# A change to a kernel

A Trainium2 kernel in Tile for eight cores. Each change is traced through the code before it is run; then its result is given, and at the end why.

## The inputs

From the reference program:

~~~python
kernel_name = 'mk_conv_attn_hybrid_d2_conv_nchw128_f0c822'
~~~

The reference program's inputs, by name, type and shape, before any split over the cores:

~~~text
x: bfloat16 [8, 128, 48, 48]
L0_conv_Wq: bfloat16 [128, 128]
L0_conv_bq: bfloat16 [128]
L0_conv_Wk: bfloat16 [128, 128]
L0_conv_bk: bfloat16 [128]
L0_conv_Wv: bfloat16 [128, 128]
L0_conv_bv: bfloat16 [128]
L0_conv_se_w1: bfloat16 [8, 128]
L0_conv_se_w2: bfloat16 [128, 8]
L0_conv_gamma: bfloat16 [1]
L1_ffn_router_w: bfloat16 [128, 8]
L1_ffn_router_b: bfloat16 [8]
L1_ffn_expert_w: bfloat16 [8, 128, 128]
L1_ffn_expert_b: bfloat16 [8, 128]
~~~

## The kernel

This version passes the check below.

~~~python
from contextlib import ExitStack
from concourse import mybir, bass, masks
F32 = mybir.dt.float32
BF = mybir.dt.bfloat16
U32 = mybir.dt.uint32
ALU = mybir.AluOpType
ACT = mybir.ActivationFunctionType
N = 2304
C = 128
NB = N // 128
E = 8
L1_CHUNKS = [3] * 6
L2_CHUNKS = [3, 3, 3, 2, 2, 2, 2, 1]
MAXB = 3
LOOKAHEAD = 2
def input_shard_spec():
    return {"x": (("core_a", "core_b", "hbm"), None, None, None)}
def spans(sizes):
    res, s = [], 0
    for n in sizes:
        res.append((s, n))
        s += n
    return res
def kernel(tc, ins, outs):
    nc = tc.nc
    out = outs[0]
    with ExitStack() as st:
        const = st.enter_context(tc.sbuf_pool(name="const", bufs=1))
        small = st.enter_context(tc.sbuf_pool(name="small", bufs=4))
        work = st.enter_context(tc.sbuf_pool(name="work", bufs=3))
        ywpool = st.enter_context(tc.sbuf_pool(name="yw", bufs=7))
        ppool = st.enter_context(tc.sbuf_pool(name="pp", bufs=8))
        ps_s = st.enter_context(tc.psum_pool(name="ps_s", bufs=3))
        ps_av = st.enter_context(tc.psum_pool(name="ps_av", bufs=2))
        ps_m = st.enter_context(tc.psum_pool(name="ps_m", bufs=3))
        def misc(shape, dt=F32):
            return ps_m.tile(shape, dt, name="misc", tag="misc")
        def load(name, shape, src, eng=None, dt=BF):
            tl = const.tile(shape, dt, name=name)
            (eng or nc.sync).dma_start(out=tl[:], in_=src)
            return tl
        x_sb = const.tile([C, N], BF, name="x_sb")
        xv = ins["x"].rearrange("b c h w -> (b c) (h w)")
        for k in range(6):
            nc.sync.dma_start(out=x_sb[:, k * 384:(k + 1) * 384], in_=xv[:, k * 384:(k + 1) * 384])
        warm = const.tile([C, 1], F32, name="warm")
        nc.vector.memset(warm[:], 0.0)
        nc.scalar.activation(warm[:], warm[:], ACT.Exp)
        blank = const.tile([C, 512], BF, name="blank")
        nc.vector.memset(blank[:], 0.0)
        def keep_warm(n, cols):
            wp = misc([C, 512])
            for _ in range(n):
                nc.tensor.matmul(wp[:, 0:cols], lhsT=blank[:, 0:128], rhs=blank[:, 0:cols], start=True, stop=True)
        wq = load("wq", [C, C], ins["L0_conv_Wq"][:, :])
        wk = load("wk", [C, C], ins["L0_conv_Wk"][:, :])
        bq = load("bq", [C, 1], ins["L0_conv_bq"][:].unsqueeze(1))
        wv = load("wv", [C, C], ins["L0_conv_Wv"][:, :])
        gam = load("gam", [C, 1], ins["L0_conv_gamma"][:].unsqueeze(0).to_broadcast([C, 1]))
        bv = load("bv", [C, 1], ins["L0_conv_bv"][:].unsqueeze(1))
        w1 = load("w1", [8, C], ins["L0_conv_se_w1"][:, :])
        w2 = load("w2", [C, 8], ins["L0_conv_se_w2"][:, :])
        rw = load("rw", [C, E], ins["L1_ffn_router_w"][:, :])
        rb = load("rb", [C, E], ins["L1_ffn_router_b"][:].unsqueeze(0).to_broadcast([C, E]))
        we = load("we", [C, E, C], ins["L1_ffn_expert_w"][:, :, :].rearrange("e d c -> d e c"))
        eb = const.tile([C, C], BF, name="eb")
        nc.gpsimd.memset(eb[:], 0.0)
        nc.sync.dma_start(out=eb[0:E, :], in_=ins["L1_ffn_expert_b"][:, :])
        gTs = const.tile([C, 3, 384], BF, name="gTs")
        gmat = const.tile([C, C], F32, name="gmat")
        nc.gpsimd.memset(gmat[:], 1.0 / 6.0)
        g3 = gmat[:].rearrange("p (q r) -> p q r", r=4)
        nc.gpsimd.affine_select(out=g3, in_=g3, pattern=[[-4, 32], [0, 4]], compare_op=ALU.is_ge, fill=0.0,
                                base=0, channel_multiplier=1)
        nc.gpsimd.affine_select(out=g3, in_=g3, pattern=[[4, 32], [0, 4]], compare_op=ALU.is_ge, fill=0.0,
                                base=3, channel_multiplier=-1)
        gmat2 = const.tile([C, C], F32, name="gmat2")
        nc.gpsimd.tensor_scalar(gmat2[:], gmat[:], 1.0 / 1536.0, None, op0=ALU.mult)
        epsc = const.tile([C, 3], F32, name="epsc")
        nc.gpsimd.memset(epsc[:], 0.0)
        nc.gpsimd.memset(epsc[:, 1:2], 1.5e-5)
        mhalf = const.tile([C, MAXB], F32, name="mhalf")
        nc.gpsimd.memset(mhalf[:], -0.5)
        ident = const.tile([C, C], BF, name="ident")
        masks.make_identity(nc, ident[:])
        identf = const.tile([C, C], F32, name="identf")
        nc.gpsimd.tensor_copy(identf[:], ident[:])
        iota8 = const.tile([C, E], U32, name="iota8")
        nc.gpsimd.iota(iota8[:], pattern=[[1, E]], base=0, channel_multiplier=0)
        v = const.tile([C, NB, 130], BF, name="v")
        nc.gpsimd.memset(v[:, :, 128:129], 1.0)
        s = const.tile([C, NB, 130], BF, name="s")
        nc.gpsimd.memset(s[:, :, 128:129], 1.0)
        stats = const.tile([C, 4, 6], F32, name="stats")
        for q, k in enumerate((0, 1, 4, 5)):
            nc.vector.bn_stats(stats[:, q, :], x_sb[:, k * 384:(k + 1) * 384])
        asum = const.tile([C, 2, 3], F32, name="asum")
        scrap = const.tile([C, 4, 384], BF, name="scrap")
        for q, k in enumerate((2, 3)):
            xs = x_sb[:, k * 384:(k + 1) * 384]
            nc.scalar.activation(scrap[:, 2 * q, :], xs, ACT.Identity, accum_out=asum[:, q, 0:1])
            nc.scalar.activation(scrap[:, 2 * q + 1, :], xs, ACT.Square, accum_out=asum[:, q, 1:2])
            nc.vector.tensor_scalar_mul(asum[:, q, 2:3], asum[:, q, 0:1], -1.0)
        mv = const.tile([C, 3], F32, name="mv")
        nc.vector.bn_aggr(mv[:, 0:2], stats[:].rearrange("p a b -> p (a b)"))
        nc.vector.scalar_tensor_tensor(mv[:, 1:2], mv[:, 0:1], mv[:, 0:1], mv[:, 1:2], op0=ALU.mult, op1=ALU.add)
        nc.vector.tensor_scalar_mul(mv[:, 2:3], mv[:, 0:1], -1.0)
        gps = misc([C, 3])
        def group_stats():
            nc.tensor.matmul(gps[:], lhsT=gmat[:], rhs=epsc[:], start=True, stop=False)
            for q in range(2):
                nc.tensor.matmul(gps[:], lhsT=gmat2[:], rhs=asum[:, q, :], start=False, stop=False)
            nc.tensor.matmul(gps[:], lhsT=gmat[:], rhs=mv[:], start=False, stop=True)
        aps = misc([C, C])
        at = const.tile([C, C], BF, name="at")
        ab = const.tile([C, 1], F32, name="ab")
        wvt = const.tile([C, C], BF, name="wvt")
        gst = const.tile([C, 3], F32, name="gst")
        ve = const.tile([C, 1], F32, name="ve")
        rstd = const.tile([C, 1], F32, name="rstd")
        xn = const.tile([C, N], BF, name="xn")
        def xn_chunk(k):
            sl = slice(k * 384, (k + 1) * 384)
            nc.vector.tensor_scalar(xn[:, sl], x_sb[:, sl], gst[:, 0:1], rstd[:, 0:1],
                                    op0=ALU.subtract, op1=ALU.mult)
        def fold_weights():
            nc.tensor.matmul(aps[:], lhsT=wq[:], rhs=wk[:], start=True, stop=True)
            nc.scalar.copy(at[:], aps[:])
            abps = misc([C, 1])
            nc.tensor.matmul(abps[:], lhsT=wk[:], rhs=bq[:], start=True, stop=True)
            nc.scalar.copy(ab[:], abps[:])
        def fold_values():
            wvps = misc([C, C], BF)
            nc.tensor.transpose(wvps[:], wv[:], ident[:])
            nc.vector.tensor_scalar_mul(wvt[:], wvps[:], gam[:, 0:1])
        g = const.tile([C, N], BF, name="g")
        def g_chunk(k):
            sl = slice(k * 384, (k + 1) * 384)
            gp = misc([C, 384])
            nc.tensor.matmul(gp[:], lhsT=at[:], rhs=xn[:, sl], start=True, stop=True)
            if k == 0:
                nc.scalar.activation(g[:, sl], gp[:], ACT.Identity, bias=ab[:, 0:1])
            else:
                nc.vector.tensor_scalar_add(g[:, sl], gp[:], ab[:, 0:1])
        def v_chunk(k):
            vp = misc([C, 3, C])
            for b in range(3):
                j = k * 3 + b
                nc.tensor.matmul(vp[:, b, :], lhsT=xn[:, j * 128:(j + 1) * 128], rhs=wvt[:], start=True, stop=True)
            nc.vector.tensor_copy(v[:, k * 3:(k + 1) * 3, 0:128], vp[:])
        xr = const.tile([C, N], F32, name="xr")
        xrt = const.tile([C, NB, C], F32, name="xrt")
        w1t = const.tile([C, 8], F32, name="w1t")
        w2t = const.tile([8, C], F32, name="w2t")
        ym = const.tile([C, 1], F32, name="ym")
        h1 = const.tile([8, 1], F32, name="h1")
        yr = const.tile([C, 1], F32, name="yr")
        alpha = const.tile([C, 1], F32, name="alpha")
        beta = const.tile([C, 1], F32, name="beta")
        def se_weights():
            w1ps = misc([C, 8], BF)
            nc.tensor.transpose(w1ps[:], w1[:], ident[0:8, 0:8])
            nc.vector.tensor_copy(w1t[:], w1ps[:])
            w2ps = misc([8, C], BF)
            nc.tensor.transpose(w2ps[:], w2[:], ident[:])
            nc.vector.tensor_copy(w2t[:], w2ps[:])
            nc.vector.tensor_add(ym[:], asum[:, 0, 0:1], asum[:, 1, 0:1])
            nc.vector.tensor_scalar(ym[:], ym[:], 1.0 / 2304.0, gst[:, 0:1], op0=ALU.mult, op1=ALU.subtract)
            nc.vector.scalar_tensor_tensor(ym[:], mv[:, 0:1], 2.0 / 3.0, ym[:], op0=ALU.mult, op1=ALU.add)
            nc.vector.tensor_mul(ym[:], ym[:], rstd[:])
        def se_hidden():
            h1p = misc([8, 1])
            nc.tensor.matmul(h1p[:], lhsT=w1t[:], rhs=ym[:], start=True, stop=True)
            nc.vector.tensor_scalar_max(h1[:], h1p[:], 0.0)
        def se_gate():
            h2p = misc([C, 1])
            nc.tensor.matmul(h2p[:], lhsT=w2t[:], rhs=h1[:], start=True, stop=True)
            ysig = const.tile([C, 1], F32, name="ysig")
            nc.scalar.activation(ysig[:], h2p[:], ACT.Tanh, scale=0.5)
            nc.vector.tensor_scalar(ysig[:], ysig[:], 0.5, 0.5, op0=ALU.mult, op1=ALU.add)
            nc.vector.tensor_mul(yr[:], ysig[:], rstd[:])
            nc.vector.tensor_scalar_add(alpha[:], yr[:], 1.0)
            gbv = const.tile([C, 1], F32, name="gbv")
            nc.vector.tensor_mul(gbv[:], gam[:], bv[:])
            nc.vector.scalar_tensor_tensor(beta[:], yr[:], gst[:, 2:3], gbv[:], op0=ALU.mult, op1=ALU.add)
            for k in range(6):
                sl = slice(k * 384, (k + 1) * 384)
                nc.gpsimd.tensor_scalar(xr[:, sl], x_sb[:, sl], alpha[:, 0:1], beta[:, 0:1],
                                        op0=ALU.mult, op1=ALU.add)
            nc.gpsimd.tensor_scalar(we[:], we[:], 0.5, None, op0=ALU.mult)
            nc.gpsimd.tensor_scalar(eb[0:E, :], eb[0:E, :], 0.5, None, op0=ALU.mult)
        def xr_chunk(k):
            xp = misc([C, 3, C])
            for b in range(3):
                j = k * 3 + b
                nc.tensor.transpose(xp[:, b, :], xr[:, j * 128:(j + 1) * 128], identf[:])
            nc.vector.tensor_copy(xrt[:, k * 3:(k + 1) * 3, :], xp[:])
        def norm_rows(src, b0, nb):
            mvb = small.tile([C, MAXB, 2], F32, name="mvb", tag="mvb")
            for b in range(nb):
                s6 = small.tile([C, 6], F32, name="s6", tag="s6")
                nc.vector.bn_stats(s6[:], src[:, b0 + b, :])
                nc.vector.bn_aggr(mvb[:, b, :], s6[:])
            ve_ = small.tile([C, MAXB], F32, name="ve_", tag="ve_")
            nc.vector.tensor_scalar_add(ve_[:, 0:nb], mvb[:, 0:nb, 1], 1e-5)
            rs = small.tile([C, MAXB], F32, name="rs", tag="rs")
            nc.gpsimd.tensor_tensor(rs[:, 0:nb], ve_[:, 0:nb], mhalf[:, 0:nb], op=ALU.pow)
            return mvb, rs
        t = const.tile([C, NB, C], F32, name="t")
        sT = const.tile([C, N], BF, name="sT")
        t2 = const.tile([C, NB, C], F32, name="t2")
        every = const.tile([C, 8, N], BF, name="every")
        rlall = const.tile([C, NB], F32, name="rlall")
        varall = const.tile([C, NB], F32, name="varall")
        nc.gpsimd.memset(gTs[:], 0.0)
        ones = const.tile([C, 1], BF, name="ones")
        nc.gpsimd.memset(ones[:], 1.0)
        seen = const.tile([1, 8], F32, name="seen")
        mine = const.tile([1, 1], F32, name="mine")
        def pick_experts(hT, gates, nb):
            lp = misc([C, MAXB, E])
            for b in range(nb):
                nc.tensor.matmul(lp[:, b, :], lhsT=hT[:, b * 128:(b + 1) * 128], rhs=rw[:], start=True, stop=True)
            lg = small.tile([C, MAXB, E], F32, name="lg", tag="lg")
            nc.vector.tensor_add(lg[:, 0:nb], lp[:, 0:nb], rb[:].unsqueeze(1).to_broadcast([C, nb, E]))
            top = small.tile([C, MAXB, 8], F32, name="top", tag="top")
            idx = small.tile([C, MAXB, 8], U32, name="idx", tag="idx")
            for b in range(nb):
                nc.vector.max(top[:, b, :], lg[:, b, :])
            dd = small.tile([C, MAXB], F32, name="dd", tag="dd")
            nc.vector.tensor_sub(dd[:, 0:nb], top[:, 0:nb, 0], top[:, 0:nb, 1])
            th = small.tile([C, 2 * MAXB], F32, name="th", tag="th")
            nc.scalar.activation(th[:, 0:nb], dd[:, 0:nb], ACT.Tanh, scale=0.5)
            nc.scalar.activation(th[:, nb:2 * nb], dd[:, 0:nb], ACT.Tanh, scale=-0.5)
            for b in range(nb):
                nc.vector.max_index(idx[:, b, :], top[:, b, :], lg[:, b, :])
            eq = small.tile([C, 2 * MAXB, E], F32, name="eq", tag="eq")
            eqv = eq[:, 0:2 * nb]
            nc.vector.tensor_tensor(eqv.rearrange("p (r b) e -> p r b e", r=2),
                                    iota8[:].unsqueeze(1).unsqueeze(1).to_broadcast([C, 2, nb, E]),
                                    idx[:, 0:nb, 0:2].rearrange("p b r -> p r b").unsqueeze(3).to_broadcast([C, 2, nb, E]),
                                    op=ALU.is_equal)
            nc.vector.scalar_tensor_tensor(eqv, th[:, 0:2 * nb].unsqueeze(2).to_broadcast([C, 2 * nb, E]), 1.0, eqv,
                                           op0=ALU.add, op1=ALU.mult)
            g32 = small.tile([C, MAXB, E], F32, name="g32", tag="g32")
            nc.vector.tensor_add(g32[:, 0:nb], eq[:, 0:nb], eq[:, nb:2 * nb])
            nc.vector.tensor_copy(gates[:, 0:nb], g32[:, 0:nb])
            return g32
        def gather_to_out(cc, recv, part, sl):
            inc = cc.remote_dma_broadcast_einops(every[:, :, sl], part, remote_sem=recv, repeat="R p f -> S p R f")
            cc.wait_inc(recv, inc, acquire=[every[:, :, sl]])
            nc.sync.dma_start(out=out.rearrange("r c h w -> c r (h w)")[:, :, sl], in_=every[:, :, sl])
        def guard_count():
            ok = const.tile([C, NB], F32, name="ok")
            okb = const.tile([C, NB], BF, name="okb")
            nc.vector.tensor_scalar(ok[:], rlall[:], 1e-25, None, op0=ALU.is_ge)
            nc.vector.scalar_tensor_tensor(ok[:], rlall[:], 1e25, ok[:], op0=ALU.is_le, op1=ALU.mult)
            nc.vector.scalar_tensor_tensor(okb[:], varall[:], 2e-5, ok[:], op0=ALU.is_ge, op1=ALU.mult)
            fl = misc([1, NB])
            nc.tensor.matmul(fl[:], lhsT=ones[:], rhs=okb[:], start=True, stop=True)
            nc.vector.reduce_sum(mine[:], fl[:], axis=mybir.AxisListType.X)
        def guard_share():
            recv = cc.sems[len(L2_CHUNKS)]
            inc = cc.remote_dma_broadcast_einops(seen[:].unsqueeze(2), mine[:], remote_sem=recv,
                                                 repeat="R p f -> S p R f")
            cc.wait_inc(recv, inc, acquire=[seen[:]])
        def guard_flag():
            tot = const.tile([1, 1], F32, name="tot")
            nc.vector.reduce_sum(tot[:], seen[:], axis=mybir.AxisListType.X)
            bad = const.tile([1, 1], mybir.dt.int32, name="bad")
            nc.vector.tensor_scalar(bad[:], tot[:], 8.0 * N - 0.5, None, op0=ALU.is_lt)
            state["bad"] = bad
        def recompute():
            def attend(ib, queries, keys, vals):
                row, prow = xr, x_sb
                for k in range(6):
                    sp = ps_s.tile([C, 512], F32, name="sp", tag="sp")
                    nc.tensor.matmul(sp[:, 0:384], lhsT=queries[:, bass.ds(ib * 128, 128)], rhs=keys[:, k * 384:(k + 1) * 384],
                                     start=True, stop=True)
                    nc.vector.tensor_copy(row[:, k * 384:(k + 1) * 384], sp[:, 0:384])
                neg = small.tile([C, 1], F32, name="neg", tag="neg")
                nc.vector.reduce_max(neg[:], row[:], axis=mybir.AxisListType.X)
                nc.vector.tensor_scalar_mul(neg[:], neg[:], -1.0)
                nc.scalar.activation(prow[:], row[:], ACT.Exp, bias=neg[:, 0:1])
                av = ps_av.tile([C, MAXB, 129], F32, name="av", tag="av")
                for k in range(6):
                    tp = misc([C, 384], BF)
                    for b in range(3):
                        j = k * 3 + b
                        nc.tensor.transpose(tp[:, b * 128:(b + 1) * 128], prow[:, j * 128:(j + 1) * 128], ident[:])
                    pt = ppool.tile([C, 512], BF, name="p", tag="p")
                    nc.vector.tensor_copy(pt[:, 0:384], tp[:])
                    for b in range(3):
                        j = k * 3 + b
                        nc.tensor.matmul(av[:, 0, :], lhsT=pt[:, b * 128:(b + 1) * 128], rhs=vals[:, j, 0:129],
                                         start=(j == 0), stop=(j == NB - 1))
                rl = small.tile([C, MAXB], F32, name="rl", tag="rl")
                nc.vector.reciprocal(rl[:, 0:1], av[:, 0, 128:129])
                return av, rl
            def normed_transpose(src, dst, dst_t):
                mvb, rs = norm_rows(src, 0, 1)
                nc.vector.tensor_scalar(dst, src[:, 0, :], mvb[:, 0, 0:1], rs[:, 0:1], op0=ALU.subtract, op1=ALU.mult)
                tp = misc([C, 384], BF)
                nc.tensor.transpose(tp[:, 0:128], dst, ident[:])
                nc.vector.tensor_copy(dst_t, tp[:, 0:128])
            tb = const.tile([C, 1, C], F32, name="tb")
            sb = const.tile([C, C], BF, name="sb")
            with tc.For_i(0, NB) as ib:
                av, rl = attend(ib, g, xn, v)
                nc.vector.scalar_tensor_tensor(tb[:, 0, :], av[:, 0, 0:128], rl[:, 0:1],
                                               xrt[:, bass.ds(ib, 1), :].rearrange("p a c -> p (a c)"),
                                               op0=ALU.mult, op1=ALU.add)
                nc.vector.tensor_copy(t[:, bass.ds(ib, 1), :], tb[:])
                normed_transpose(tb, sb[:], sT[:, bass.ds(ib * 128, 128)])
                nc.vector.tensor_copy(s[:, bass.ds(ib, 1), 0:128], sb[:].unsqueeze(1))
            with tc.For_i(0, NB) as ib:
                av, rl = attend(ib, sT, sT, s)
                nc.vector.scalar_tensor_tensor(tb[:, 0, :], av[:, 0, 0:128], rl[:, 0:1],
                                               t[:, bass.ds(ib, 1), :].rearrange("p a c -> p (a c)"),
                                               op0=ALU.mult, op1=ALU.add)
                hT = work.tile([C, 384], BF, name="hT", tag="hT")
                normed_transpose(tb, sb[:], hT[:, 0:128])
                gates = small.tile([C, MAXB, E], BF, name="gates", tag="gates")
                g32 = pick_experts(hT, gates, 1)
                gtp = misc([E, 384], BF)
                nc.tensor.transpose(gtp[:, 0:128], gates[:, 0, :], ident[:])
                gT = gTs[:, 0, :]
                nc.scalar.copy(gT[0:E, 0:128], gtp[:, 0:128])
                yw = ywpool.tile([C, E, C], BF, name="yw", tag="yw")
                zb = work.tile([C, MAXB, C], BF, name="z", tag="z")
                nc.vector.tensor_copy(zb[:, 0, :], tb[:, 0, :])
                for q in range(2):
                    gated(yw, hT, g32, 0, q, False)
                op = misc([C, MAXB, C])
                nc.tensor.matmul(op[:, 0, :], lhsT=eb[:], rhs=gT[:, 0:128], start=True, stop=False)
                nc.tensor.matmul(op[:, 0, :], lhsT=zb[:, 0, :], rhs=ident[:], start=False, stop=False)
                for e in range(E):
                    nc.tensor.matmul(op[:, 0, :], lhsT=yw[:, e, :], rhs=ident[:], start=False, stop=(e == E - 1))
                nc.scalar.copy(g[:, bass.ds(ib * 128, 128)], op[:, 0, :])
            with tc.collective(replica_groups=[list(range(8))], shared_outs=[every[:]], sems=1) as cc2:
                gather_to_out(cc2, cc2.sems[0], g[:], slice(0, N))
        clock = [0]
        items = []
        drained = []
        state = {}
        class item:
            def __init__(self, f, cost, base, after=(), held=False):
                self.f, self.cost, self.base, self.after, self.held, self.out = f, cost, base, after, held, None
                items.append(self)
            def ready(self):
                if any(dep.out is None for dep, _ in self.after):
                    return float("inf")
                return max([self.base] + [dep.out + d for dep, d in self.after])
            def emit(self):
                items.remove(self)
                self.out = max(clock[0], self.ready())
                self.f()
                clock[0] += self.cost
        def fill(room, quiet):
            while room > 0:
                able = [(it.ready(), n, it) for n, it in enumerate(items) if not (quiet and it.held)]
                if not able or min(able)[0] > clock[0]:
                    return
                it = min(able)[2]
                it.emit()
                room -= it.cost
        def post1(k, b0, nb, av):
            rl = rlall[:, b0:b0 + nb]
            nc.vector.reciprocal(rl, av[:, 0:nb, 128])
            for b in range(nb):
                nc.vector.scalar_tensor_tensor(t[:, b0 + b, :], av[:, b, 0:128], rl[:, b:b + 1], xrt[:, b0 + b, :],
                                               op0=ALU.mult, op1=ALU.add)
            mvb, rs = norm_rows(t, b0, nb)
            nc.gpsimd.tensor_copy(varall[:, b0:b0 + nb], mvb[:, 0:nb, 1])
            for b in range(nb):
                nc.vector.tensor_scalar(s[:, b0 + b, 0:128], t[:, b0 + b, :], mvb[:, b, 0:1], rs[:, b:b + 1],
                                        op0=ALU.subtract, op1=ALU.mult)
            def transposes():
                tp = misc([C, 384], BF)
                for b in range(nb):
                    nc.tensor.transpose(tp[:, b * 128:(b + 1) * 128], s[:, b0 + b, 0:128], ident[:])
                nc.vector.tensor_copy(sT[:, b0 * 128:(b0 + nb) * 128], tp[:, 0:nb * 128])
            item(transposes, 200, clock[0] + (4300 if b0 + nb == NB else 5400))
        def gated(yw, hT, g32, b, q, on_act):
            spare = drained and b % 2 == 0
            yp = ps_s.tile([C, 4, C], F32, name="sp", tag="sp") if spare else misc([C, 4, C])
            nc.tensor.matmul(yp[:].rearrange("p e c -> p (e c)"), lhsT=hT[:, b * 128:(b + 1) * 128],
                             rhs=we[:, q * 4:(q + 1) * 4, :].rearrange("p e c -> p (e c)"), start=True, stop=True)
            if on_act:
                for e in range(4):
                    nc.scalar.activation(yw[:, q * 4 + e, :], yp[:, e, :], ACT.Copy,
                                         scale=g32[:, b, q * 4 + e:q * 4 + e + 1])
            else:
                nc.vector.tensor_tensor(yw[:, q * 4:(q + 1) * 4, :], yp[:],
                                        g32[:, b, q * 4:(q + 1) * 4].unsqueeze(2).to_broadcast([C, 4, C]),
                                        op=ALU.mult)
        def post2(k, b0, nb, av):
            W = nb * 128
            tail = len(L2_CHUNKS) - 1 - k
            on_pe = (nb - 1,) if tail >= 3 else (0, 1, 2)
            rl = small.tile([C, MAXB], F32, name="rl", tag="rl")
            nc.vector.reciprocal(rl[:, 0:nb], av[:, 0:nb, 128])
            for b in range(nb):
                nc.vector.scalar_tensor_tensor(t2[:, b0 + b, :], av[:, b, 0:128], rl[:, b:b + 1], t[:, b0 + b, :],
                                               op0=ALU.mult, op1=ALU.add)
            mvb, rs = norm_rows(t2, b0, nb)
            hn = work.tile([C, MAXB, C], BF, name="hn", tag="hn")
            hT = work.tile([C, 384], BF, name="hT", tag="hT")
            gates = small.tile([C, MAXB, E], BF, name="gates", tag="gates")
            gT = gTs[:, k % 3, :]
            oT = work.tile([C, 384], BF, name="oT", tag="oT")
            z = work.tile([C, MAXB, C], BF, name="z", tag="z")
            yws = [ywpool.tile([C, E, C], BF, name="yw", tag="yw") for _ in range(nb)]
            st = {}
            for b in range(nb):
                nc.vector.tensor_scalar(hn[:, b, :], t2[:, b0 + b, :], mvb[:, b, 0:1], rs[:, b:b + 1],
                                        op0=ALU.subtract, op1=ALU.mult)
            def transposes():
                hp = misc([C, 384], BF)
                for b in range(nb):
                    nc.tensor.transpose(hp[:, b * 128:(b + 1) * 128], hn[:, b, :], ident[:])
                nc.scalar.copy(hT[:, 0:W], hp[:, 0:W])
                for b in range(nb):
                    if b in on_pe:
                        nc.gpsimd.tensor_copy(z[:, b, :], t2[:, b0 + b, :])
            def router():
                st["g32"] = pick_experts(hT, gates, nb)
            def gate_t():
                gtp = misc([E, 384], BF)
                for b in range(nb):
                    nc.tensor.transpose(gtp[:, b * 128:(b + 1) * 128], gates[:, b, :], ident[:])
                nc.scalar.copy(gT[0:E, 0:W], gtp[:, 0:W])
            def expert(b, q):
                return lambda: gated(yws[b], hT, st["g32"], b, q, tail <= 1 and q == 1)
            def total(b):
                def f():
                    yw = yws[b]
                    nc.gpsimd.tensor_add(yw[:, 0:4], yw[:, 0:4], yw[:, 4:8])
                    nc.gpsimd.tensor_add(yw[:, 0:2], yw[:, 0:2], yw[:, 2:4])
                    nc.gpsimd.tensor_add(yw[:, 0], yw[:, 0], yw[:, 1])
                    nc.gpsimd.tensor_add(z[:, b, :], yw[:, 0], t2[:, b0 + b, :])
                return f
            def finish():
                op = misc([C, MAXB, C])
                mms = [(op[:, 0:nb, :].rearrange("p b c -> p (b c)"), eb[:], gT[:, 0:W])]
                for b in range(nb):
                    mms.append((op[:, b, :], z[:, b, :], ident[:]))
                    if b in on_pe:
                        mms += [(op[:, b, :], yws[b][:, e, :], ident[:]) for e in range(E)]
                for n, (o, lhsT, rhs) in enumerate(mms):
                    nc.tensor.matmul(o, lhsT=lhsT, rhs=rhs, start=(n == 0), stop=(n == len(mms) - 1))
                nc.scalar.copy(oT[:, 0:W], op[:, 0:nb, :].rearrange("p b c -> p (b c)"))
                gather_to_out(cc, cc.sems[k], oT[:, 0:W], slice(b0 * 128, (b0 + nb) * 128))
            tr = item(transposes, 66 * nb, clock[0] + 2000 + 1000 * nb)
            ro = item(router, 20 * nb, 0, [(tr, 950)])
            gt = item(gate_t, 66 * nb, 0, [(ro, 4500 if tail else 2400)])
            prev, gap = ro, 2300 + 100 * nb
            after = [(gt, 700)]
            for b in range(nb):
                for q in range(2):
                    prev, gap = item(expert(b, q), 262, 0, [(prev, gap)], held=tail > 1), 700
                if b not in on_pe:
                    after.append((item(total(b), 0, 0, [(prev, 700)]), 2700))
            after.append((prev, 1300))
            item(finish, 66 * nb + 528 * len([b for b in range(nb) if b in on_pe]) + 66 * nb, 0, after)
        steps = []
        for layer, chunks in ((1, L1_CHUNKS), (2, L2_CHUNKS)):
            for k, (b0, nb) in enumerate(spans(chunks)):
                per = (3, 2, 1)[nb - 1]
                steps += [(layer, k, b0, nb, range(j, j + per)) for j in range(0, NB, per)]
        ptiles = {}
        avs = {}
        def scores(i):
            layer, k, b0, nb, js = steps[i]
            W = nb * 128
            keys, queries = (xn, g) if layer == 1 else (sT, sT)
            sp = ps_s.tile([C, 512], F32, name="sp", tag="sp")
            for n, j in enumerate(js):
                nc.tensor.matmul(sp[:, n * W:(n + 1) * W], lhsT=keys[:, j * 128:(j + 1) * 128],
                                 rhs=queries[:, b0 * 128:b0 * 128 + W], start=True, stop=True)
            W *= len(js)
            p = ppool.tile([C, 512], BF, name="p", tag="p")
            nc.scalar.activation(p[:, 0:W], sp[:, 0:W], ACT.Exp, bias=(0.0 if layer == 1 else -128.0))
            ptiles[i] = p
        def accumulate(i):
            layer, k, b0, nb, js = steps[i]
            if js[0] == 0:
                avs[layer, k] = ps_av.tile([C, MAXB, 129], F32, name="av", tag="av")
            av = avs[layer, k]
            p = ptiles.pop(i)
            vals = v if layer == 1 else s
            for n, j in enumerate(js):
                for b in range(nb):
                    q = n * nb + b
                    nc.tensor.matmul(av[:, b, :], lhsT=p[:, q * 128:(q + 1) * 128], rhs=vals[:, j, 0:129],
                                     start=(j == 0 and b == 0), stop=(j == NB - 1 and b == nb - 1))
        def step_cost(i):
            return 132 * steps[i][3] * len(steps[i][4])
        total = len(steps)
        with (tc.collective(replica_groups=[list(range(8))], shared_outs=[every[:], seen[:]],
                            sems=len(L2_CHUNKS) + 1) as cc,
              tc.manual_schedule(engines={mybir.EngineType.PE})):
            keep_warm(11, 512)
            group_stats()
            nc.vector.tensor_scalar(ve[:], gps[:, 0:1], gps[:, 2:3], gps[:, 1:2], op0=ALU.mult, op1=ALU.add)
            nc.vector.tensor_copy(gst[:], gps[:])
            nc.gpsimd.tensor_tensor(rstd[:], ve[:], mhalf[:, 0:1], op=ALU.pow)
            fold_weights()
            fold_values()
            keep_warm(6, 128)
            xn_chunk(0)
            g_chunk(0)
            v_chunk(0)
            xn_chunk(1)
            scores(0)
            scores(1)
            xn_chunk(2)
            for k in range(3, 6):
                item((lambda k: lambda: xn_chunk(k))(k), 0, 200 + 900 * (k - 3))
            for n, k in enumerate(range(1, 6)):
                item((lambda k: lambda: v_chunk(k))(k), 200, 250 + 1100 * n)
            se = item(se_weights, 140, 1000)
            se = item(se_hidden, 20, 0, [(se, 1500)])
            se = item(se_gate, 20, 0, [(se, 900)])
            for k in range(6):
                item((lambda k: lambda: xr_chunk(k))(k), 400, 6000 + 1000 * k)
            for k in range(1, 6):
                item((lambda k: lambda: g_chunk(k))(k), 200, 6200 + 7000 * (k - 1))
            ended = -9999
            for i in range(total):
                if i + LOOKAHEAD < total:
                    scores(i + LOOKAHEAD)
                layer, k, b0, nb, js = steps[i]
                fill(330, layer == 2 and clock[0] < ended)
                accumulate(i)
                clock[0] += step_cost(i)
                if js[-1] == NB - 1:
                    av = avs.pop((layer, k))
                    if layer == 1:
                        post1(k, b0, nb, av)
                        if k == len(L1_CHUNKS) - 1:
                            gc = item(guard_count, 20, clock[0] + 5600)
                            gs = item(guard_share, 0, 0, [(gc, 2400)])
                            item(guard_flag, 0, 0, [(gs, 8000)])
                    else:
                        post2(k, b0, nb, av)
                        ended = clock[0] + 900 + 650 * nb
            drained.append(True)
            wp = ps_s.tile([C, 512], F32, name="sp", tag="sp")
            while items:
                it = min((it.ready(), n, it) for n, it in enumerate(items))[2]
                while clock[0] + 66 < it.ready():
                    nc.tensor.matmul(wp[:, 0:128], lhsT=blank[:, 0:128], rhs=blank[:, 0:128], start=True, stop=True)
                    clock[0] += 66
                it.emit()
        with tc.If(nc.values_load(state["bad"][:], min_val=0, max_val=1) != 0, preferred_fallthrough_block=False):
            recompute()
~~~

## The check

Each version is built for the chip and then run in the instruction-level simulator with its race detector on. The run must end, and the outputs must be finite and agree with the reference within bounds. A version can fail by a data race, a semaphore race, a deadlock, NaN or inf, wrong values, a read of memory that it has not written, or a refusal by the build. The simulator fills memory that was never written with NaN and refuses most reads of bytes that still belong to an earlier tile. Tile gives a tile its slot at its first write; tiles of one tag take their slots in the order in which the code first writes them, while other ready work may be reordered; a deadlock over slots is found when the kernel is built.

## Change 1, to the kernel above

~~~diff
--- before.py
+++ after.py
@@ -187,6 +187,7 @@
                 sl = slice(k * 384, (k + 1) * 384)
                 nc.gpsimd.tensor_scalar(xr[:, sl], x_sb[:, sl], alpha[:, 0:1], beta[:, 0:1],
                                         op0=ALU.mult, op1=ALU.add)
+        def halve_experts():
             nc.gpsimd.tensor_scalar(we[:], we[:], 0.5, None, op0=ALU.mult)
             nc.gpsimd.tensor_scalar(eb[0:E, :], eb[0:E, :], 0.5, None, op0=ALU.mult)
         def xr_chunk(k):
@@ -195,17 +196,19 @@
                 j = k * 3 + b
                 nc.tensor.transpose(xp[:, b, :], xr[:, j * 128:(j + 1) * 128], identf[:])
             nc.vector.tensor_copy(xrt[:, k * 3:(k + 1) * 3, :], xp[:])
-        def norm_rows(src, b0, nb):
+        def row_stats(src, b0, nb):
             mvb = small.tile([C, MAXB, 2], F32, name="mvb", tag="mvb")
+            s6 = small.tile([C, MAXB, 6], F32, name="s6", tag="s6")
             for b in range(nb):
-                s6 = small.tile([C, 6], F32, name="s6", tag="s6")
-                nc.vector.bn_stats(s6[:], src[:, b0 + b, :])
-                nc.vector.bn_aggr(mvb[:, b, :], s6[:])
+                nc.vector.bn_stats(s6[:, b, :], src[:, b0 + b, :])
+            for b in range(nb):
+                nc.vector.bn_aggr(mvb[:, b, :], s6[:, b, :])
             ve_ = small.tile([C, MAXB], F32, name="ve_", tag="ve_")
             nc.vector.tensor_scalar_add(ve_[:, 0:nb], mvb[:, 0:nb, 1], 1e-5)
             rs = small.tile([C, MAXB], F32, name="rs", tag="rs")
+            return mvb, ve_, rs
+        def row_rstd(ve_, rs, nb):
             nc.gpsimd.tensor_tensor(rs[:, 0:nb], ve_[:, 0:nb], mhalf[:, 0:nb], op=ALU.pow)
-            return mvb, rs
         t = const.tile([C, NB, C], F32, name="t")
         sT = const.tile([C, N], BF, name="sT")
         t2 = const.tile([C, NB, C], F32, name="t2")
@@ -217,7 +220,7 @@
         nc.gpsimd.memset(ones[:], 1.0)
         seen = const.tile([1, 8], F32, name="seen")
         mine = const.tile([1, 1], F32, name="mine")
-        def pick_experts(hT, gates, nb):
+        def pick_experts(hT, nb):
             lp = misc([C, MAXB, E])
             for b in range(nb):
                 nc.tensor.matmul(lp[:, b, :], lhsT=hT[:, b * 128:(b + 1) * 128], rhs=rw[:], start=True, stop=True)
@@ -235,11 +238,13 @@
             for b in range(nb):
                 nc.vector.max_index(idx[:, b, :], top[:, b, :], lg[:, b, :])
             eq = small.tile([C, 2 * MAXB, E], F32, name="eq", tag="eq")
-            eqv = eq[:, 0:2 * nb]
-            nc.vector.tensor_tensor(eqv.rearrange("p (r b) e -> p r b e", r=2),
+            nc.vector.tensor_tensor(eq[:, 0:2 * nb].rearrange("p (r b) e -> p r b e", r=2),
                                     iota8[:].unsqueeze(1).unsqueeze(1).to_broadcast([C, 2, nb, E]),
                                     idx[:, 0:nb, 0:2].rearrange("p b r -> p r b").unsqueeze(3).to_broadcast([C, 2, nb, E]),
                                     op=ALU.is_equal)
+            return th, eq
+        def gate_values(th, eq, gates, nb):
+            eqv = eq[:, 0:2 * nb]
             nc.vector.scalar_tensor_tensor(eqv, th[:, 0:2 * nb].unsqueeze(2).to_broadcast([C, 2 * nb, E]), 1.0, eqv,
                                            op0=ALU.add, op1=ALU.mult)
             g32 = small.tile([C, MAXB, E], F32, name="g32", tag="g32")
@@ -298,7 +303,8 @@
                 nc.vector.reciprocal(rl[:, 0:1], av[:, 0, 128:129])
                 return av, rl
             def normed_transpose(src, dst, dst_t):
-                mvb, rs = norm_rows(src, 0, 1)
+                mvb, ve_, rs = row_stats(src, 0, 1)
+                row_rstd(ve_, rs, 1)
                 nc.vector.tensor_scalar(dst, src[:, 0, :], mvb[:, 0, 0:1], rs[:, 0:1], op0=ALU.subtract, op1=ALU.mult)
                 tp = misc([C, 384], BF)
                 nc.tensor.transpose(tp[:, 0:128], dst, ident[:])
@@ -321,7 +327,7 @@
                 hT = work.tile([C, 384], BF, name="hT", tag="hT")
                 normed_transpose(tb, sb[:], hT[:, 0:128])
                 gates = small.tile([C, MAXB, E], BF, name="gates", tag="gates")
-                g32 = pick_experts(hT, gates, 1)
+                g32 = gate_values(*pick_experts(hT, 1), gates, 1)
                 gtp = misc([E, 384], BF)
                 nc.tensor.transpose(gtp[:, 0:128], gates[:, 0, :], ident[:])
                 gT = gTs[:, 0, :]
@@ -339,48 +345,65 @@
                 nc.scalar.copy(g[:, bass.ds(ib * 128, 128)], op[:, 0, :])
             with tc.collective(replica_groups=[list(range(8))], shared_outs=[every[:]], sems=1) as cc2:
                 gather_to_out(cc2, cc2.sems[0], g[:], slice(0, N))
-        clock = [0]
+        now = {"pe": 0, "dve": 0, "pool": 0, "act": 0}
         items = []
         drained = []
         state = {}
         class item:
-            def __init__(self, f, cost, base, after=(), held=False):
-                self.f, self.cost, self.base, self.after, self.held, self.out = f, cost, base, after, held, None
+            def __init__(self, f, after=(), base=0, pe=0, dve=0, pool=0, act=0):
+                self.f, self.after, self.base, self.out = f, after, base, None
+                self.cost = {"pe": pe, "dve": dve, "pool": pool, "act": act}
                 items.append(self)
             def ready(self):
                 if any(dep.out is None for dep, _ in self.after):
                     return float("inf")
-                return max([self.base] + [dep.out + d for dep, d in self.after])
+                at = max([self.base] + [dep.out + d for dep, d in self.after])
+                return max(at, now["dve"] - 500) if self.cost["pe"] and self.cost["dve"] else at
             def emit(self):
                 items.remove(self)
-                self.out = max(clock[0], self.ready())
+                at = self.ready()
+                for eng in ("pe", "dve", "pool", "act"):
+                    if self.cost[eng]:
+                        at = now[eng] = max(now[eng], at + (0 if eng == "pe" else 150)) + self.cost[eng]
+                self.out = at
                 self.f()
-                clock[0] += self.cost
-        def fill(room, quiet):
+        def fill(room):
             while room > 0:
-                able = [(it.ready(), n, it) for n, it in enumerate(items) if not (quiet and it.held)]
-                if not able or min(able)[0] > clock[0]:
+                able = [(it.ready(), n, it) for n, it in enumerate(items)]
+                if not able or min(able)[0] > now["pe"]:
                     return
                 it = min(able)[2]
                 it.emit()
-                room -= it.cost
+                room -= it.cost["pe"]
+        def normalise(k, b0, nb, av, rl, resid, res, dst, extra):
+            st = {}
+            def stats():
+                nc.vector.reciprocal(rl, av[:, 0:nb, 128])
+                for b in range(nb):
+                    nc.vector.scalar_tensor_tensor(res[:, b0 + b, :], av[:, b, 0:128], rl[:, b:b + 1],
+                                                   resid[:, b0 + b, :], op0=ALU.mult, op1=ALU.add)
+                st["mvb"], st["ve"], st["rs"] = row_stats(res, b0, nb)
+            def power():
+                row_rstd(st["ve"], st["rs"], nb)
+                extra(st["mvb"])
+            def scale():
+                for b in range(nb):
+                    nc.vector.tensor_scalar(dst[:, b, 0:128], res[:, b0 + b, :], st["mvb"][:, b, 0:1],
+                                            st["rs"][:, b:b + 1], op0=ALU.subtract, op1=ALU.mult)
+            it = item(stats, base=now["pe"], dve=700 + 540 * nb)
+            it.emit()
+            it = item(power, [(it, -400)], pool=(505, 664, 824)[nb - 1])
+            return item(scale, [(it, -150)], dve=256 * nb)
         def post1(k, b0, nb, av):
-            rl = rlall[:, b0:b0 + nb]
-            nc.vector.reciprocal(rl, av[:, 0:nb, 128])
-            for b in range(nb):
-                nc.vector.scalar_tensor_tensor(t[:, b0 + b, :], av[:, b, 0:128], rl[:, b:b + 1], xrt[:, b0 + b, :],
-                                               op0=ALU.mult, op1=ALU.add)
-            mvb, rs = norm_rows(t, b0, nb)
-            nc.gpsimd.tensor_copy(varall[:, b0:b0 + nb], mvb[:, 0:nb, 1])
-            for b in range(nb):
-                nc.vector.tensor_scalar(s[:, b0 + b, 0:128], t[:, b0 + b, :], mvb[:, b, 0:1], rs[:, b:b + 1],
-                                        op0=ALU.subtract, op1=ALU.mult)
+            def extra(mvb):
+                nc.gpsimd.tensor_copy(varall[:, b0:b0 + nb], mvb[:, 0:nb, 1])
             def transposes():
                 tp = misc([C, 384], BF)
                 for b in range(nb):
                     nc.tensor.transpose(tp[:, b * 128:(b + 1) * 128], s[:, b0 + b, 0:128], ident[:])
                 nc.vector.tensor_copy(sT[:, b0 * 128:(b0 + nb) * 128], tp[:, 0:nb * 128])
-            item(transposes, 200, clock[0] + (4300 if b0 + nb == NB else 5400))
+            it = normalise(k, b0, nb, av, rlall[:, b0:b0 + nb], xrt, t, s[:, b0:b0 + nb, :], extra)
+            item(transposes, [(it, 150 if b0 + nb < NB else -200)], pe=200, dve=265)
         def gated(yw, hT, g32, b, q, on_act):
             spare = drained and b % 2 == 0
             yp = ps_s.tile([C, 4, C], F32, name="sp", tag="sp") if spare else misc([C, 4, C])
@@ -399,11 +422,6 @@
             tail = len(L2_CHUNKS) - 1 - k
             on_pe = (nb - 1,) if tail >= 3 else (0, 1, 2)
             rl = small.tile([C, MAXB], F32, name="rl", tag="rl")
-            nc.vector.reciprocal(rl[:, 0:nb], av[:, 0:nb, 128])
-            for b in range(nb):
-                nc.vector.scalar_tensor_tensor(t2[:, b0 + b, :], av[:, b, 0:128], rl[:, b:b + 1], t[:, b0 + b, :],
-                                               op0=ALU.mult, op1=ALU.add)
-            mvb, rs = norm_rows(t2, b0, nb)
             hn = work.tile([C, MAXB, C], BF, name="hn", tag="hn")
             hT = work.tile([C, 384], BF, name="hT", tag="hT")
             gates = small.tile([C, MAXB, E], BF, name="gates", tag="gates")
@@ -412,30 +430,30 @@
             z = work.tile([C, MAXB, C], BF, name="z", tag="z")
             yws = [ywpool.tile([C, E, C], BF, name="yw", tag="yw") for _ in range(nb)]
             st = {}
-            for b in range(nb):
-                nc.vector.tensor_scalar(hn[:, b, :], t2[:, b0 + b, :], mvb[:, b, 0:1], rs[:, b:b + 1],
-                                        op0=ALU.subtract, op1=ALU.mult)
+            def copy_z(mvb):
+                for b in range(nb):
+                    if b in on_pe:
+                        nc.gpsimd.tensor_copy(z[:, b, :], t2[:, b0 + b, :])
             def transposes():
                 hp = misc([C, 384], BF)
                 for b in range(nb):
                     nc.tensor.transpose(hp[:, b * 128:(b + 1) * 128], hn[:, b, :], ident[:])
                 nc.scalar.copy(hT[:, 0:W], hp[:, 0:W])
-                for b in range(nb):
-                    if b in on_pe:
-                        nc.gpsimd.tensor_copy(z[:, b, :], t2[:, b0 + b, :])
             def router():
-                st["g32"] = pick_experts(hT, gates, nb)
+                st["th"], st["eq"] = pick_experts(hT, nb)
+            def gate():
+                st["g32"] = gate_values(st["th"], st["eq"], gates, nb)
             def gate_t():
                 gtp = misc([E, 384], BF)
                 for b in range(nb):
                     nc.tensor.transpose(gtp[:, b * 128:(b + 1) * 128], gates[:, b, :], ident[:])
                 nc.scalar.copy(gT[0:E, 0:W], gtp[:, 0:W])
-            def expert(b, q):
-                return lambda: gated(yws[b], hT, st["g32"], b, q, tail <= 1 and q == 1)
-            def total(b):
+            def add_halves(b):
+                yw = yws[b]
+                return lambda: nc.gpsimd.tensor_add(yw[:, 0:4], yw[:, 0:4], yw[:, 4:8])
+            def add_rest(b):
                 def f():
                     yw = yws[b]
-                    nc.gpsimd.tensor_add(yw[:, 0:4], yw[:, 0:4], yw[:, 4:8])
                     nc.gpsimd.tensor_add(yw[:, 0:2], yw[:, 0:2], yw[:, 2:4])
                     nc.gpsimd.tensor_add(yw[:, 0], yw[:, 0], yw[:, 1])
                     nc.gpsimd.tensor_add(z[:, b, :], yw[:, 0], t2[:, b0 + b, :])
@@ -450,19 +468,25 @@
                 for n, (o, lhsT, rhs) in enumerate(mms):
                     nc.tensor.matmul(o, lhsT=lhsT, rhs=rhs, start=(n == 0), stop=(n == len(mms) - 1))
                 nc.scalar.copy(oT[:, 0:W], op[:, 0:nb, :].rearrange("p b c -> p (b c)"))
+            def send():
                 gather_to_out(cc, cc.sems[k], oT[:, 0:W], slice(b0 * 128, (b0 + nb) * 128))
-            tr = item(transposes, 66 * nb, clock[0] + 2000 + 1000 * nb)
-            ro = item(router, 20 * nb, 0, [(tr, 950)])
-            gt = item(gate_t, 66 * nb, 0, [(ro, 4500 if tail else 2400)])
-            prev, gap = ro, 2300 + 100 * nb
+            it = normalise(k, b0, nb, av, rl[:, 0:nb], t, t2, hn, copy_z)
+            it = item(transposes, [(it, 150)], pe=66 * nb)
+            it = item(router, [(it, 800)], pe=20 * nb, dve=500 + 154 * nb)
+            it = item(gate, [(it, 150)], dve=600)
+            gt = item(gate_t, [(it, 150)], pe=66 * nb)
             after = [(gt, 700)]
             for b in range(nb):
                 for q in range(2):
-                    prev, gap = item(expert(b, q), 262, 0, [(prev, gap)], held=tail > 1), 700
+                    on_act = tail <= 1 and q == 1
+                    y = item((lambda b, q, a: lambda: gated(yws[b], hT, st["g32"], b, q, a))(b, q, on_act),
+                             [(it, -300)], pe=262, dve=(0 if on_act else 610), act=(1010 if on_act else 0))
+                    after.append((y, 150))
                 if b not in on_pe:
-                    after.append((item(total(b), 0, 0, [(prev, 700)]), 2700))
-            after.append((prev, 1300))
-            item(finish, 66 * nb + 528 * len([b for b in range(nb) if b in on_pe]) + 66 * nb, 0, after)
+                    y = item(add_halves(b), [(y, 0)], pool=1150)
+                    after.append((item(add_rest(b), [(y, -100)], pool=1600), 100))
+            it = item(finish, after, pe=66 * nb * 2 + 528 * len([b for b in range(nb) if b in on_pe]))
+            item(send, [(it, 600)], pool=50)
         steps = []
         for layer, chunks in ((1, L1_CHUNKS), (2, L2_CHUNKS)):
             for k, (b0, nb) in enumerate(spans(chunks)):
@@ -499,7 +523,7 @@
         total = len(steps)
         with (tc.collective(replica_groups=[list(range(8))], shared_outs=[every[:], seen[:]],
                             sems=len(L2_CHUNKS) + 1) as cc,
-              tc.manual_schedule(engines={mybir.EngineType.PE})):
+              tc.manual_schedule(engines={mybir.EngineType.PE, mybir.EngineType.DVE, mybir.EngineType.Pool})):
             keep_warm(11, 512)
             group_stats()
             nc.vector.tensor_scalar(ve[:], gps[:, 0:1], gps[:, 2:3], gps[:, 1:2], op0=ALU.mult, op1=ALU.add)
@@ -516,42 +540,42 @@
             scores(1)
             xn_chunk(2)
             for k in range(3, 6):
-                item((lambda k: lambda: xn_chunk(k))(k), 0, 200 + 900 * (k - 3))
+                item((lambda k: lambda: xn_chunk(k))(k), base=200 + 900 * (k - 3), dve=290)
             for n, k in enumerate(range(1, 6)):
-                item((lambda k: lambda: v_chunk(k))(k), 200, 250 + 1100 * n)
-            se = item(se_weights, 140, 1000)
-            se = item(se_hidden, 20, 0, [(se, 1500)])
-            se = item(se_gate, 20, 0, [(se, 900)])
+                item((lambda k: lambda: v_chunk(k))(k), base=250 + 1100 * n, pe=200, dve=465)
+            se = item(se_weights, base=1000, pe=140, dve=600)
+            se = item(se_hidden, [(se, 150)], pe=20, dve=70)
+            se = item(se_gate, [(se, 150)], pe=20, dve=900, pool=3850)
+            item(halve_experts, base=18000, pool=1800)
             for k in range(6):
-                item((lambda k: lambda: xr_chunk(k))(k), 400, 6000 + 1000 * k)
+                item((lambda k: lambda: xr_chunk(k))(k), base=6000 + 1000 * k, pe=400, dve=465)
             for k in range(1, 6):
-                item((lambda k: lambda: g_chunk(k))(k), 200, 6200 + 7000 * (k - 1))
-            ended = -9999
+                item((lambda k: lambda: g_chunk(k))(k), base=6200 + 7000 * (k - 1), pe=200, dve=525)
             for i in range(total):
                 if i + LOOKAHEAD < total:
                     scores(i + LOOKAHEAD)
                 layer, k, b0, nb, js = steps[i]
-                fill(330, layer == 2 and clock[0] < ended)
+                fill(330)
                 accumulate(i)
-                clock[0] += step_cost(i)
+                now["pe"] += step_cost(i)
+                now["act"] = max(now["act"], now["pe"] - 800)
                 if js[-1] == NB - 1:
                     av = avs.pop((layer, k))
                     if layer == 1:
                         post1(k, b0, nb, av)
                         if k == len(L1_CHUNKS) - 1:
-                            gc = item(guard_count, 20, clock[0] + 5600)
-                            gs = item(guard_share, 0, 0, [(gc, 2400)])
-                            item(guard_flag, 0, 0, [(gs, 8000)])
+                            gc = item(guard_count, base=now["pe"] + 5600, pe=20, dve=400)
+                            gs = item(guard_share, [(gc, 300)], pool=50)
+                            item(guard_flag, [(gs, 8000)], dve=200)
                     else:
                         post2(k, b0, nb, av)
-                        ended = clock[0] + 900 + 650 * nb
             drained.append(True)
             wp = ps_s.tile([C, 512], F32, name="sp", tag="sp")
             while items:
                 it = min((it.ready(), n, it) for n, it in enumerate(items))[2]
-                while clock[0] + 66 < it.ready():
+                while it.cost["pe"] and now["pe"] + 66 < it.ready():
                     nc.tensor.matmul(wp[:, 0:128], lhsT=blank[:, 0:128], rhs=blank[:, 0:128], start=True, stop=True)
-                    clock[0] += 66
+                    now["pe"] += 66
                 it.emit()
         with tc.If(nc.values_load(state["bad"][:], min_val=0, max_val=1) != 0, preferred_fallthrough_block=False):
             recompute()
~~~

### Trace

1. The diff in order.
 - `halve_experts` leaves `se_gate`: Pool writes to `we` and `eb[0:E]`.
 - `norm_rows` becomes `row_stats` (tags mvb, s6 now [C,3,6], ve_, rs) and `row_rstd` (Pool pow).
 - `pick_experts` returns `th, eq`; `gate_values` makes g32 and `gates`.
 - `recompute` calls the split helpers.
 - `clock` becomes `now` with four engines; `item`, `ready`, `emit`, `fill` change; `held` goes.
 - `normalise` splits post1/post2 into stats (emitted at once), power, scale; `copy_z` moves the first write of `z` into power.
 - `total` becomes `add_halves` and `add_rest`; the gather leaves `finish` for `send`.
 - `manual_schedule` adds DVE and Pool; the start-up items get costs; the drain loop changes.

2. Operands. `s6[:, b, :]` is six fp32 and `bn_aggr` takes it into two, as before. `rl` arrives as an AP of width nb and is sliced `rl[:, b:b + 1]`. `dst[:, b, 0:128]` works on `s[:, b0:b0+nb, :]` and on `hn` (width 128). Pool operands are all SBUF (`ve_`, `rs`, `mvb`, `z`, `t2`, `yw`), which matters because the Trainium skill's PSUM page bars GpSimd from PSUM. s6 grows by 48 bytes in 4 slots, so no space sum is needed.

3. Does Python emission order still put each producer before its consumer? This depends on the simulated clocks, so the first chunk is run by hand. Each step adds 132·3 = 396.
 - i=1, pe 396: X3 (dve 640), V1 (pe 596, dve 1211). End of i=2: 1388.
 - i=3: se_weights (pe 1528, dve 2278), X4 (dve 2568). i=5, pe 2320: X5 (dve 2858).
 - i=6, pe 2716: V2 is ready at dve-500 = 2358, emitted; `accumulate(6)` needs block 6, which V2 wrote just before.
 - i=7: V3 (dve 4127). i=8: V4 (dve 4723). i=9: se_hidden (dve 4793). i=10: V5 (dve 5735). i=11: se_gate (pool 10635).
 `accumulate(9)`, `(12)`, `(15)` need V3, V4, V5: all earlier. `scores(9)`, emitted at i=7, needs X3, from i=1; X4 and X5 precede `scores(12)` and `scores(15)`, and each precedes its V.

4. Is `xr` written before `xr_chunk` reads it? se_gate went out at i=11. XR0 has ready max(6000, 6635-500) = 6135 and goes at i=13, pe 6328. i=14: g_chunk(1). i=15, 16, 17: XR1, XR2, XR3. `scores(18)` at i=16 reads g[384:768], written at i=14. post1(0) after i=17 reads xrt blocks 0-2, from i=13. Both hold, though g_chunk(1) is only two steps ahead.

5. Middle: can the guard `now["dve"] - 500` starve g_chunk? After i=17 pe is 10108; stats takes dve to 12647. XR4 goes at i=24, power at 25 with XR5, scale at 26 (dve 15063), g_chunk(2) at i=28 with ready 14563, transposes at i=29. The need is `scores(36)` at i=34. Chunk 1 ends at 18436; g_chunk(3) is ready near 20406 and goes at i=41, needed at i=52. g_chunk(4) becomes ready near 27934 against need about 32300, g_chunk(5) near 35462 against 39828. `halve_experts` goes at i=35, far before any expert.

6. Last layer-1 chunk, ending at i=107 at T. Layer 2 reads sT block 15 in `scores(123)`, emitted at i=121. Stats: dve T+2470. Power ready T+2070, emitted at i=114 (T+2376), pool out T+3044. Scale ready T+2894, emitted at i=116, out T+3812. Transposes ready T+3612, emitted at i=118 (T+3960). That is three steps ahead. `accumulate(123)` reads s blocks from the scale at i=116. guard_count has base T+5600, so every power item that fills `varall` and every stats that fills `rlall` has gone out. The deadline of `scores(123)` holds.

7. Within layer 2: can an item run before its key exists? `ready()` gives inf until each dep has `out`, so `st["ve"]`, `st["th"]`, `st["g32"]` exist. Negative gaps such as `[(it, -300)]` only shift time, not emission after the dependency. `add_halves` depends only on the q=1 expert; does q=0 precede it? With on_act false both have equal ready and q=0 has the lower list index, so it goes first. With on_act true (tail <= 1) q=1 has no dve cost and may go before q=0, but then `on_pe` is (0,1,2) and no add_halves exists; `finish` waits on every expert through `after.append((y, 150))`, and on gate_t and add_rest. Inside the loop `it` stays the gate item.

8. Now that PE, DVE and Pool run in code order, can a slot claim wait on a reader further down? A cycle needs more than bufs live tiles at a first write.
 - av (2): its readers are in stats, emitted at once.
 - misc and sp: read within the item that writes them; `wp` holds one sp slot in the drain and two remain.
 - mvb, ve_, rs (4): stats to scale, about 3200 of PE time; chunk ends are further apart than a quarter of that.
 - th, eq, gates, g32 (4), hn, hT (3): at most two chunks overlap in steady state.
 - z (3): z(k) is claimed in power(k) and needs finish(k-3). An nb=3 chunk takes about 10000 (7128 plus about 2950 of items), with DVE about 8300 and Pool about 6400, so nothing falls steadily behind; finish comes roughly 13000 after the chunk end. Two-block chunks take about 6900 with DVE near 6100. z(7) needs finish(4), near T4+11000, while power(7) is near T4+18000 or later.
 - yw (7): chunks 4, 5, 6 and 7 hold 2+2+2+1 = 7 even if none is released; chunks 2, 3, 4 hold 7 too. Chunk 3's second tile needs chunk 1's first, long finished.
 - oT (3): send follows finish by 600.
 No backward dependency is found; start-up misc slots go wp, gps, aps, and the gps readers on DVE stand before the wvps evacuation.

9. `gTs[:, k % 3]`: gate_t(k+3) must follow finish(k) in code; the spacing of z in step 8 covers it.

10. Collectives. All eight cores emit identical orders, and a core's broadcast stands before its `wait_inc` on the same semaphore. `cc.sems[k]` is used once per chunk and `cc.sems[8]` by guard_share alone. If a wait stalls in-order Pool, the peers' matching sends depend only on earlier code, so there is no circle. Where wait_inc is placed is not printed, but any order following the code gives this.

11. Drain loop. `while it.cost["pe"] and now["pe"] + 66 < it.ready()` ends because ready() does not depend on pe. The tuples carry unique n, so items are never compared. An acyclic chain always has a finite minimum. guard_flag is emitted here at the latest, so `state["bad"]` exists. The removed name `total(b)` no longer shadows the outer count.

12. `recompute` uses `gate_values(*pick_experts(hT, 1), gates, 1)`: argument order th, eq, gates, nb matches. `row_rstd(ve_, rs, 1)` precedes the read of rs.

13. Weighing. Arithmetic is unchanged and only order moved. The riskiest new access is `scores(123)` reading sT block 15 after the delayed scale and transposes; it closes on `item(transposes, [(it, 150 if b0 + nb < NB else -200)], ...)`, which goes out at i=118 against i=121. The remaining doubt is slot pressure late in layer 2, where the timings were only estimated. The forecast is a pass.

Verdict before the run: it passes the check (chance of passing: 85 in 100).

### Result

The version deadlocked.

~~~text
concourse.bass_interp.DeadlockException: Deadlock detected!
Tile z_2318 (needed by I-2374, InstTensorCopy from kernel.py::436) is waiting for a slot of tag 'z' (without tag= or offset=, a tile's tag is its name) of pool 'work' (bufs=3); all of that tag's slots are held by z_1845, z_1991, z_2147.
If the tiles on a line above must be live at the same time, raise bufs= for their tag or give some of them another tag.
Core 0, ins I-2375, InstTensorCopy from kernel.py::436 deadlocked waiting for instruction I-2374, InstTensorCopy from kernel.py::436 to start in instruction I-2375
Core 0, ins I-2388, InstTensorTensor from kernel.py::453 deadlocked waiting for instruction I-2375, InstTensorCopy from kernel.py::436 to start in instruction I-2388
Core 0, ins I-2422, InstTensorTensor from kernel.py::457 deadlocked waiting for instruction I-2388, InstTensorTensor from kernel.py::453 to complete in instruction I-2422
Core 0, ins I-2423, InstTensorTensor from kernel.py::458 deadlocked waiting for instruction I-2388, InstTensorTensor from kernel.py::453 to complete in instruction I-2423
Core 0, ins I-2423, InstTensorTensor from kernel.py::458 deadlocked waiting for instruction I-2422, InstTensorTensor from kernel.py::457 to complete in instruction I-2423
Core 0, ins I-2424, InstTensorTensor from kernel.py::459 deadlocked waiting for instruction I-2388, InstTensorTensor from kernel.py::453 to complete in instruction I-2424
Core 0, ins I-2424, InstTensorTensor from kernel.py::459 deadlocked waiting for instruction I-2423, InstTensorTensor from kernel.py::458 to complete in instruction I-2424
Core 0, ins I-2424, InstTensorTensor from kernel.py::459 deadlocked waiting for instruction I-2422, InstTensorTensor from kernel.py::457 to complete in instruction I-2424
Core 0, ins I-2478, InstMatmult from kernel.py::469 deadlocked waiting for instruction I-2424, InstTensorTensor from kernel.py::459 to complete in instruction I-2478
Core 0, ins I-2479, InstMatmult from kernels/tile_o
~~~

## Trying a fix

Line 436 is `copy_z`; two copies into z_2318 mean `on_pe = (0, 1, 2)` with two blocks. Replaying the clocks gives chunk 5; z_1845, z_1991, z_2147 are chunks 2, 3, 4. The guard `now["dve"] - 500` holds the experts back while every chunk end adds `stats` at once. With the end of layer 2's chunk 0 as time 0, chunk 5 ends near 36094 with three of chunk 2's experts unemitted; `power(5)` follows near 37900. Chunk 2's `add_halves` (I-2388) and `add_rest` (I-2422 to I-2424) stand behind that first write in Pool's fixed order, and what is likely its `finish` on PE (I-2478; then the message is cut) waits for I-2424. `extra(st["mvb"])` in `power` sets it off. A claim must follow `finish(k-3)`; gating `power` also protects `hn`, `hT` and `gTs[:, k % 3]`, which more z slots would not.

~~~diff
--- before.py
+++ after.py
@@ -376,5 +376,5 @@
                 it.emit()
                 room -= it.cost["pe"]
-        def normalise(k, b0, nb, av, rl, resid, res, dst, extra):
+        def normalise(k, b0, nb, av, rl, resid, res, dst, extra, before=()):
             st = {}
             def stats():
@@ -393,5 +393,5 @@
             it = item(stats, base=now["pe"], dve=700 + 540 * nb)
             it.emit()
-            it = item(power, [(it, -400)], pool=(505, 664, 824)[nb - 1])
+            it = item(power, [(it, -400), *before], pool=(505, 664, 824)[nb - 1])
             return item(scale, [(it, -150)], dve=256 * nb)
         def post1(k, b0, nb, av):
@@ -471,5 +471,6 @@
             def send():
                 gather_to_out(cc, cc.sems[k], oT[:, 0:W], slice(b0 * 128, (b0 + nb) * 128))
-            it = normalise(k, b0, nb, av, rl[:, 0:nb], t, t2, hn, copy_z)
+            before = [(state["finish", k - 3], 0)] if k >= 3 else []
+            it = normalise(k, b0, nb, av, rl[:, 0:nb], t, t2, hn, copy_z, before)
             it = item(transposes, [(it, 150)], pe=66 * nb)
             it = item(router, [(it, 800)], pe=20 * nb, dve=500 + 154 * nb)
@@ -487,4 +488,5 @@
                     after.append((item(add_rest(b), [(y, -100)], pool=1600), 100))
             it = item(finish, after, pe=66 * nb * 2 + 528 * len([b for b in range(nb) if b in on_pe]))
+            state["finish", k] = it
             item(send, [(it, 600)], pool=50)
         steps = []
~~~

`ready()` stays infinite until `finish(k-3)` is out, so z never needs a fourth slot, and the dependencies only point to earlier chunks. Chunks 3 and 4 already satisfy the gate. From chunk 4 on, three unfinished chunks hold at most 2·2+3 = 7 yw tiles; chunk 3's experts follow `finish(1)`. `mvb` and `ve_` are still claimed at chunk ends, but need only the scale and power of four chunks earlier. The residual risk is another order dependence in the drain loop. Chance of passing: 87 in 100.

The patched version passed the check.

The run confirms that code order gated by `finish(k-3)` removes the deadlock; the replayed clocks and the choice of chunk 5 stay unconfirmed, and the patched version was not run on a chip. The patch cures the fault but adds more order than z needs: pow and `scale` must now stand after `finish(k-3)` too. No run tested the protection of `gTs` alone.

## Why change 1 failed

On an engine under `manual_schedule`, the first write of a tile must not stand before an instruction that the release of the slot it takes needs, directly or through what another engine's fixed order makes wait. The rule comes from slots being given at first write, with Pool kept in code order. Before the change Pool was not in `manual_schedule`, so ready adds could overtake a `z` copy that waited for its slot, and an earlier `finish` could then free one.

On a chip. The build stops while the instructions are being ordered, so no program exists and nothing reaches a chip.

The trace in hindsight. Step 8 is the faulty one. It stated the right condition, "z(k) is claimed in power(k) and needs finish(k-3)", then closed it with "about 6900" per two-block chunk. That counts 4752 of attention plus 2144 of items, so it assumes the items are emitted on time. Once experts are deferred, attention goes on without them and the next `post2` can come sooner. The step tested only z(7) against finish(4), leaving z(5) and z(6) unworked.

Its "No backward dependency is found" was therefore false: the message shows one. Its "at most two chunks overlap in steady state" is contradicted too, since three earlier chunks still hold `z` tiles when a fourth claims one. Step 9 rested on the same spacing: if `gate_t(k+3)` preceded `finish(k)`, `gTs[:, k % 3, :]` would be overwritten. Whether that would have occurred was not run; the patched version excludes it, because `gate_t(k+3)` follows `power(k+3)`, which follows `finish(k)`. Step 10's supposed Pool stall does not arise, because `wait_inc` by default executes nothing and holds no engine.

To carry over. When a change fixes Pool's order in code order and moves a tile's first write into an early item, check for every chunk that nothing which the release of the tile `bufs` chunks back needs is held up behind that write; emitting the release first is a sufficient way to ensure it. Reckon the chunk length without the deferred items.
